# Sandwich-normalised transformer layer with causal attention and a ternary gated FFN

A Trainium2 kernel in Tile, and a series of changes to it. Each change is traced through the code, then its result is given.

The attention part walks 32 heads as `n` (two batches, eight head pairs, `j` for the head in a pair), and for each head eight query tiles `i`. TensorE computes scores into `ps_s`, VectorE and ScalarE do the softmax, and DMA transposes turn the probabilities as two 16-bit halves that `join` writes back into `pt` tiles. `values` multiplies them with V into `zs`, and `output_units` adds the output projection of each pair into `acc`. Projections of the next pair (seven products with pre-added blocks), row statistics and the mean absolute weights are slotted between the query tiles through `fill` and `side`, and weights are loaded at the head of a step. The FFN part builds ternary weights, splits activations into a high and a low part and accumulates in PSUM; the tile framework derives waits from tile accesses and from the slots of each pool's tags.

## The reference

~~~python
import numpy as np
import jax
import jax.numpy as jnp
def _softmax(x, axis=-1):
    return jax.nn.softmax(x, axis=axis)
def _gelu(x):
    return jax.nn.gelu(x, approximate=True)
def _silu(x):
    return jax.nn.silu(x)
def _sigmoid(x):
    return jax.nn.sigmoid(x)
def _layernorm(x, axis=-1, eps=1e-05):
    m = jnp.mean(x, axis=axis, keepdims=True)
    v = jnp.var(x, axis=axis, keepdims=True)
    return (x - m) / jnp.sqrt(v + eps)
def _scatter_add(tgt, idx, src, axis=0):
    return tgt.at[idx].add(src)
def _segment_sum(src, seg, n):
    return jax.ops.segment_sum(src, seg, n)
kernel_name = 'mk_sandwich_d1_jaxref_r4_ddaa05'
def setup_inputs(seed: int=0):
    np.random.seed(seed)
    _w = jnp.asarray
    def _L0_attn_setup():
        import jax, jax.numpy as jnp
        import numpy as np
        import math
        D_MODEL = 512
        N_HEADS = 16
        D_HEAD = 128
        BATCH = 2
        SEQ = 512
        key = jax.random.key(seed)
        ks = jax.random.split(key, 5)
        std = 0.02
        x = jax.random.normal(ks[0], (BATCH, SEQ, D_MODEL), dtype=jnp.float32)
        W_Q = std * jax.random.normal(ks[1], (N_HEADS, D_HEAD, D_MODEL), dtype=jnp.float32)
        W_K = std * jax.random.normal(ks[2], (N_HEADS, D_HEAD, D_MODEL), dtype=jnp.float32)
        W_V = std * jax.random.normal(ks[3], (N_HEADS, D_HEAD, D_MODEL), dtype=jnp.float32)
        W_O = std * jax.random.normal(ks[4], (N_HEADS, D_MODEL, D_HEAD), dtype=jnp.float32)
        return {'x': x, 'W_Q': W_Q, 'W_K': W_K, 'W_V': W_V, 'W_O': W_O}
    _L0_attn_in = _L0_attn_setup()
    def _L0_ffn_setup():
        import jax, jax.numpy as jnp
        import numpy as np
        D_MODEL = 512
        HIDDEN = int(2 * D_MODEL * 4 / 3)
        def ternary_quant(w):
            s = jnp.mean(jnp.abs(w))
            q = jnp.clip(jnp.round(w / s), -1.0, 1.0) * s
            return w + jax.lax.stop_gradient(q - w)
        key = jax.random.key(seed)
        k0, k1, k2, k3 = jax.random.split(key, 4)
        x = jax.random.normal(k0, (4, 1024, D_MODEL), dtype=jnp.float32)
        std_in = 1.0 / np.sqrt(D_MODEL)
        std_h = 1.0 / np.sqrt(HIDDEN)
        w1 = jax.random.uniform(k1, (HIDDEN, D_MODEL), jnp.float32, -std_in, std_in)
        w3 = jax.random.uniform(k2, (HIDDEN, D_MODEL), jnp.float32, -std_in, std_in)
        w2 = jax.random.uniform(k3, (D_MODEL, HIDDEN), jnp.float32, -std_h, std_h)
        return {'x': x, 'w1': w1, 'w3': w3, 'w2': w2}
    _L0_ffn_in = _L0_ffn_setup()
    _d = {'L0_attn_x': _L0_attn_in['x'], 'L0_attn_W_Q': _L0_attn_in['W_Q'], 'L0_attn_W_K': _L0_attn_in['W_K'], 'L0_attn_W_V': _L0_attn_in['W_V'], 'L0_attn_W_O': _L0_attn_in['W_O'], 'L0_ffn_w1': _L0_ffn_in['w1'], 'L0_ffn_w3': _L0_ffn_in['w3'], 'L0_ffn_w2': _L0_ffn_in['w2']}
    _x0 = _d['L0_attn_x']
    _d['L0_attn_x'] = jax.random.normal(jax.random.fold_in(jax.random.key(seed), 1), (2, 1024, 512), dtype=_x0.dtype)
    del _x0
    return _d
def reference(L0_attn_x, L0_attn_W_Q, L0_attn_W_K, L0_attn_W_V, L0_attn_W_O, L0_ffn_w1, L0_ffn_w3, L0_ffn_w2):
    def _L0_attn_ref(x, W_Q, W_K, W_V, W_O):
        import jax, jax.numpy as jnp
        import numpy as np
        import math
        D_MODEL = 512
        N_HEADS = 16
        D_HEAD = 128
        BATCH = 2
        SEQ = 512
        d_head = W_Q.shape[1]
        seq_len = x.shape[1]
        scale = 1.0 / math.sqrt(d_head)
        q = jnp.einsum('bsd,hed->bhse', x, W_Q)
        k = jnp.einsum('bsd,hed->bhse', x, W_K)
        v = jnp.einsum('bsd,hed->bhse', x, W_V)
        scores = jnp.einsum('bhse,bhme->bhsm', q, k) * scale
        causal = jnp.triu(jnp.ones((seq_len, seq_len), dtype=bool), k=1)
        scores = jnp.where(causal, jnp.float32(-1000000000.0), scores)
        pattern = jax.nn.softmax(scores, axis=-1)
        z = jnp.einsum('bhsm,bhme->bhse', pattern, v)
        out = jnp.einsum('bhse,hde->bsd', z, W_O)
        return out
    def _L0_ffn_ref(x, w1, w3, w2):
        import jax, jax.numpy as jnp
        import numpy as np
        D_MODEL = 512
        HIDDEN = int(2 * D_MODEL * 4 / 3)
        def ternary_quant(w):
            s = jnp.mean(jnp.abs(w))
            q = jnp.clip(jnp.round(w / s), -1.0, 1.0) * s
            return w + jax.lax.stop_gradient(q - w)
        w1q = ternary_quant(w1)
        w3q = ternary_quant(w3)
        w2q = ternary_quant(w2)
        h1 = jnp.einsum('bsd,hd->bsh', x, w1q)
        h3 = jnp.einsum('bsd,hd->bsh', x, w3q)
        g = jax.nn.silu(h1) * h3
        return jnp.einsum('bsh,dh->bsd', g, w2q)
    x = L0_attn_x
    x = x + _layernorm(_L0_attn_ref(_layernorm(x, axis=-1), L0_attn_W_Q, L0_attn_W_K, L0_attn_W_V, L0_attn_W_O), axis=-1)
    x = x + _layernorm(_L0_ffn_ref(_layernorm(x, axis=-1), L0_ffn_w1, L0_ffn_w3, L0_ffn_w2), axis=-1)
    return x
_drawn_inputs = setup_inputs
def setup_inputs(seed=0):
    import zlib
    import numpy as np
    out = dict(_drawn_inputs(seed))
    spreads = {}
    factors = {}
    for name, (base, spread) in spreads.items():
        noise = np.random.default_rng([zlib.crc32(name.encode()), seed]).standard_normal(out[name].shape)
        drawn = base * np.exp(spread * noise) if base else spread * noise
        out[name] = jnp.asarray(drawn.astype(out[name].dtype))
    for name, factor in factors.items():
        out[name] = (out[name] * factor).astype(out[name].dtype)
    return out
~~~

## The kernel

This version passes the check below.

~~~python
from contextlib import ExitStack
import concourse.bass as bass
import concourse.tile as tile
from concourse import mybir
from concourse.bass import ds, ts
from concourse.masks import make_identity
from concourse._compat import with_exitstack
FP = mybir.dt.float32
FR = mybir.dt.float32r
U16 = mybir.dt.uint16
AF = mybir.ActivationFunctionType
ALU = mybir.AluOpType
AX = mybir.AxisListType
PSUM = bass.MemoryType.PSUM
P = 128
EPS = 1e-5
MASKED = -1.0e9
KEPT = 3.0e38
@with_exitstack
def sandwich_kernel(
    ctx: ExitStack,
    tc: tile.TileContext,
    x: bass.AP,
    wq: bass.AP,
    wk: bass.AP,
    wv: bass.AP,
    wo: bass.AP,
    w1: bass.AP,
    w3: bass.AP,
    w2: bass.AP,
    out: bass.AP,
):
    nc = tc.nc
    B, S, D = x.shape
    NP = wq.shape[0]
    F = w1.shape[1]
    NC = D // P
    NT = S // P
    QB = 512
    QT = QB // P
    TB = 512
    NF = (F + P - 1) // P
    FL = F - (NF - 1) * P
    FC = 455
    NS = F // FC
    assert NS * FC == F and B == 2 and S == 2 * TB and NC == 4
    SCALE = 1.0 / float(P) ** 0.5
    const = ctx.enter_context(tc.tile_pool(name="const", bufs=1))
    ident = const.tile([P, P], FP, name="ident")
    make_identity(nc, ident)
    causal = const.tile([P, P], FP, name="causal")
    nc.gpsimd.memset(causal, KEPT)
    nc.gpsimd.affine_select(
        out=causal, in_=causal, compare_op=ALU.is_ge, fill=MASKED,
        base=0, pattern=[[-1, P]], channel_multiplier=1,
    )
    ones = const.tile([P, P], FP, name="ones")
    nc.gpsimd.memset(ones, 1.0)
    eps = const.tile([P, 1], FP, name="eps")
    nc.gpsimd.memset(eps, EPS)
    keep = ctx.enter_context(tc.tile_pool(name="keep", bufs=1))
    acc = keep.tile([P, NT, D], FP, name="acc")
    scales = [keep.tile([P, 3], FP, name=f"scales{k}") for k in range(3)]
    mv_in = [keep.tile([P, NT, 2], FP, name=f"mv_in{b}") for b in range(B)]
    mv_mid = [keep.tile([P, NT, 2], FP, name=f"mv_mid{b}") for b in range(B)]
    r_mid = [keep.tile([P, NT], FP, name=f"r_mid{b}") for b in range(B)]
    small = ctx.enter_context(tc.tile_pool(name="small", bufs=4))
    xblocks = ctx.enter_context(tc.tile_pool(name="xblocks", bufs=8))
    dram = ctx.enter_context(
        tc.tile_pool(name="dram", bufs=1, space=bass.MemoryType.DRAM)
    )
    mid0 = dram.tile([S, D], FP, name="mid0")
    def row_stats(mv, src):
        st = small.tile([P, nc.vector.BN_STATS_DIM], FP, name="bnst")
        nc.vector.bn_stats(out=st, in_=src)
        nc.vector.bn_aggr(out=mv, in_=st)
    def reciprocal_std(mv, n, r=None):
        if r is None:
            r = small.tile([P, n], FP, name="rstd", tag=f"rstd{n}")
        nc.scalar.activation(r, mv[:, :, 1], AF.Sqrt, bias=eps)
        nc.vector.reciprocal(r, r)
        return r
    def normalise(dst, src, mv, r, t):
        nc.vector.tensor_scalar(
            dst, src, mv[:, t, 0:1], r[:, t : t + 1], ALU.subtract, ALU.mult
        )
    def pieces(k):
        if k < 2:
            w = (w1, w3)[k]
            return [
                (w[ts(c, P), ts(j, FC)], P, FC) for c in range(NC) for j in range(NS)
            ]
        return [
            (w2[ds(c * P, P if c < NF - 1 else FL), :], P if c < NF - 1 else FL, D)
            for c in range(NF)
        ]
    def mean_abs_units(k, pool, psum_pool):
        todo = pieces(k)
        part = keep.tile([P, len(todo)], FP, name=f"part{k}")
        def one(n):
            src, rows, cols = todo[n]
            if n == 0:
                nc.gpsimd.memset(part, 0.0)
            raw = pool.tile([P, D], FP, name="xt")
            nc.sync.dma_start(raw[:rows, :cols], src)
            nc.vector.tensor_reduce(
                part[:rows, n : n + 1], raw[:rows, :cols], axis=AX.X, op=ALU.add,
                apply_absolute_value=True,
            )
        def last():
            tot = small.tile([P, 1], FP, name="wtot")
            nc.vector.tensor_reduce(tot, part, axis=AX.X, op=ALU.add)
            ps = psum_pool.tile([P, 512], FP, name="tr")
            nc.tensor.matmul(ps[:, 0:1], lhsT=ones, rhs=tot, start=True, stop=True)
            for i, f in enumerate((0.5, -0.5, 1.0)):
                nc.vector.tensor_scalar(
                    scales[k][:, i : i + 1], ps[:, 0:1], 1.0 / (D * F), f,
                    ALU.mult, ALU.mult,
                )
        return [lambda n=n: one(n) for n in range(len(todo))] + [last]
    def ternary(dst, w, sc, tmp):
        nc.gpsimd.tensor_scalar(tmp, w, sc[:, 1:2], None, ALU.is_lt)
        nc.vector.scalar_tensor_tensor(dst, w, sc[:, 0:1], tmp, ALU.is_gt, ALU.subtract)
    split = {}
    def split_unit(b, tb, t, stage, psum_pool, tag):
        if t == 0:
            split[b, tb] = [xblocks.tile([P, 2, TB], FR, name="xb") for _ in range(4)]
        bl = split[b, tb]
        tt = tb * QT + t
        xt = stage.tile([P, D], FP, name="xt")
        if b == 0:
            nc.sync.dma_start(xt, mid0[ts(tt, P), :])
            src = xt
        else:
            src = acc[:, tt, :]
        normalise(xt, src, mv_mid[b], r_mid[b], tt)
        ps = psum_pool.tile([P, NC, P], FP, name="trx", tag=tag)
        for c in range(NC):
            nc.tensor.transpose(ps[:, c, :], xt[:, ts(c, P)], ident)
        for h in range(2):
            hi, lo = bl[h][:, :, ts(t, P)], bl[2 + h][:, :, ts(t, P)]
            nc.scalar.copy(hi, ps[:, 2 * h : 2 * h + 2, :])
            nc.vector.tensor_tensor(lo, ps[:, 2 * h : 2 * h + 2, :], hi, ALU.subtract)
    with ExitStack() as att:
        ppool = att.enter_context(tc.tile_pool(name="p", bufs=2))
        wpool = att.enter_context(tc.tile_pool(name="w", bufs=6))
        cpool = att.enter_context(tc.tile_pool(name="c", bufs=2))
        qkpool = att.enter_context(tc.tile_pool(name="qk", bufs=2))
        vpool = att.enter_context(tc.tile_pool(name="v", bufs=2))
        hpool = att.enter_context(tc.tile_pool(name="half", bufs=2))
        htpool = att.enter_context(tc.tile_pool(name="halfT", bufs=4))
        ptpool = att.enter_context(tc.tile_pool(name="pt", bufs=2))
        zpool = att.enter_context(tc.tile_pool(name="z", bufs=2))
        tpool = att.enter_context(tc.tile_pool(name="t", bufs=3))
        xpool = att.enter_context(tc.tile_pool(name="x", bufs=3))
        ps_s = att.enter_context(tc.tile_pool(name="ps_s", bufs=2, space=PSUM))
        ps_t = att.enter_context(tc.tile_pool(name="ps_t", bufs=1, space=PSUM))
        ps_m = att.enter_context(tc.tile_pool(name="ps_m", bufs=3, space=PSUM))
        xs, blocks, r_in = {}, {}, {}
        def stats_unit(b, t):
            if b == 0:
                xt = acc[:, t, :]
            else:
                xt = xpool.tile([P, D], FP, name="xt")
            nc.sync.dma_start(xt, x[b, ts(t, P), :])
            row_stats(mv_in[b][:, t, :], xt)
        def std_unit(b, t0, n):
            if b not in r_in:
                r_in[b] = keep.tile([P, NT], FP, name=f"r_in{b}")
            reciprocal_std(mv_in[b][:, t0 : t0 + n, :], n, r_in[b][:, t0 : t0 + n])
        def block_unit(b, t):
            k, tl = divmod(t, QT)
            if tl == 0:
                blocks[b, k] = [xblocks.tile([P, 2, TB], FP, name="xb") for _ in range(2)]
            if b == 0:
                src = xt = acc[:, t, :]
            else:
                src = xt = xpool.tile([P, D], FP, name="xt")
                nc.sync.dma_start(xt, x[b, ts(t, P), :])
            normalise(xt, src, mv_in[b], r_in[b], t)
            ps = ps_t.tile([P, NC, P], FP, name="tr")
            for c in range(NC):
                nc.tensor.transpose(ps[:, c, :], xt[:, ts(c, P)], ident)
            for j in range(2):
                dst = blocks[b, k][j][:, :, ts(tl, P)]
                if b == 0 and j == 1:
                    nc.vector.tensor_copy(dst, ps[:, 2 * j : 2 * j + 2, :])
                else:
                    nc.scalar.copy(dst, ps[:, 2 * j : 2 * j + 2, :])
        def sums_unit(b):
            eng = nc.vector if b == 0 else nc.gpsimd
            (b11, b21), (b12, b22) = blocks[b, 0], blocks[b, 1]
            t1, t2, t3, t4 = (xblocks.tile([P, 2, TB], FP, name="xb") for _ in range(4))
            eng.tensor_tensor(t1, b12, b11, ALU.subtract)
            eng.tensor_tensor(t2, b22, t1, ALU.subtract)
            eng.tensor_tensor(t3, b22, b12, ALU.subtract)
            eng.tensor_tensor(t4, b21, t2, ALU.subtract)
            xs[b] = [b11, b21, b22, t4, t1, t2, t3]
        weights = {}
        def load_weight(kind, pr):
            w = wpool.tile([P, NC, 2 * P], FP, name="w_sb")
            if kind == 3:
                nc.sync.dma_start(w, wo[pr].rearrange("p h (c d) -> p (h c) d", c=2))
                weights[kind, pr] = w.rearrange("p (h c) d -> p h (c d)", h=2)
                return
            nc.sync.dma_start(w, (wq, wk, wv)[kind][pr])
            a11, a12 = w[:, 0:2, 0:P], w[:, 2:4, 0:P]
            a21, a22 = w[:, 0:2, P : 2 * P], w[:, 2:4, P : 2 * P]
            sums = cpool.tile([P, 4, 2, P], FP, name="sums")
            s1, s2, s3, s4 = (sums[:, k] for k in range(4))
            nc.gpsimd.tensor_tensor(s1, a21, a22, ALU.add)
            nc.gpsimd.tensor_tensor(s2, s1, a11, ALU.subtract)
            nc.gpsimd.tensor_tensor(s3, a11, a21, ALU.subtract)
            nc.gpsimd.tensor_tensor(s4, a12, s2, ALU.subtract)
            weights[kind, pr] = [a11, a12, s4, a22, s1, s2, s3]
        proj = {}
        def project_units(g, kind):
            b, pr = divmod(g, NP)
            held = {}
            def product(n, ps, start):
                a, bb = weights[kind, pr][n - 1], xs[b][n - 1]
                for c in range(2):
                    if kind < 2:
                        nc.tensor.matmul(
                            ps, lhsT=a[:, c, :], rhs=bb[:, c, :],
                            start=start and c == 0, stop=True, skip_group_check=True,
                        )
                        continue
                    for t in range(QT):
                        nc.tensor.matmul(
                            ps[:, ts(t, P)], lhsT=bb[:, c, ts(t, P)], rhs=a[:, c, :],
                            start=start and c == 0 and t == 0, stop=True,
                            skip_group_check=True,
                        )
            scale = SCALE if kind == 0 else 1.0
            def part(i, k):
                if kind < 2:
                    return proj[g, kind][:, i, ts(k, TB)]
                return proj[g, kind][:, ts(k, QT), ts(i, P)]
            def shaped(ps):
                return ps if kind < 2 else ps.rearrange("p (t e) -> p t e", t=QT)
            def copy(dst, ps):
                if kind == 0:
                    nc.scalar.mul(dst, ps, SCALE)
                else:
                    nc.scalar.copy(dst, ps)
            def keep_copy(name, ps):
                held[name] = tpool.tile([P, TB], FP, name="held")
                copy(held[name], ps)
            def plus(dst, ps, name):
                other = shaped(held[name])
                if kind == 0:
                    nc.vector.scalar_tensor_tensor(
                        dst, shaped(ps), SCALE, other, ALU.mult, ALU.add
                    )
                else:
                    nc.vector.tensor_tensor(dst, shaped(ps), other, ALU.add)
            def u1():
                if kind < 2:
                    proj[g, kind] = qkpool.tile([P, 2, S], FP, name=("q", "k")[kind])
                else:
                    proj[g, kind] = vpool.tile([P, NT, 2 * P], FP, name="v_sb")
                held["x"] = ps_m.tile([P, TB], FP, name="mm")
                product(1, held["x"], True)
                keep_copy("p1", held["x"])
            def u2():
                held["y"] = ps_m.tile([P, TB], FP, name="mm")
                product(2, held["y"], True)
                plus(part(0, 0), held["y"], "p1")
            def u3():
                product(6, held["x"], False)
                keep_copy("u2", held["x"])
            def u4():
                product(5, held["y"], True)
                keep_copy("p5", held["y"])
            def u5():
                product(7, held["x"], False)
                plus(part(1, 1), held["x"], "p5")
            def u6():
                product(3, held["y"], False)
                plus(part(0, 1), held["y"], "u2")
            def u7():
                product(4, held["x"], False)
                copy(part(1, 0), shaped(held["x"]))
            return [u1, u2, u3, u4, u5, u6, u7]
        zs = {}
        def output_units(g):
            b, pr = divmod(g, NP)
            def unit(t):
                ps = ps_m.tile([P, TB], FP, name="mm")
                for j in range(2):
                    nc.tensor.matmul(
                        ps, lhsT=zs[g][:, j, ts(t, P)], rhs=weights[3, pr][:, j, :],
                        start=(j == 0), stop=(j == 1),
                    )
                if pr == 0:
                    nc.vector.tensor_copy(acc[:, t, :], ps)
                else:
                    nc.vector.tensor_tensor(acc[:, t, :], ps, acc[:, t, :], ALU.add)
            return [lambda t=t: unit(t) for t in range(NT)]
        def scores(n, i):
            g, j = divmod(n, 2)
            qT, kT = proj[g, 0][:, j, :], proj[g, 1][:, j, :]
            L = (i + 1) * P
            s_ps = ps_s.tile([P, S], FP, name="s_ps")
            for k0 in range(0, L, 512):
                kl = min(512, L - k0)
                nc.tensor.matmul(
                    s_ps[:, ds(k0, kl)], lhsT=qT[:, ts(i, P)], rhs=kT[:, ds(k0, kl)],
                    start=True, stop=True,
                )
            nc.vector.tensor_tensor(
                s_ps[:, ts(i, P)], s_ps[:, ts(i, P)], causal, ALU.min
            )
            nm = small.tile([P, 1], FP, name="nm")
            nc.vector.tensor_reduce(
                nm, s_ps[:, :L], axis=AX.X, op=ALU.max, negate=True
            )
            p_sb = ppool.tile([P, S], FP, name="p_sb")
            rs = small.tile([P, 1], FP, name="rs")
            nc.scalar.activation(
                p_sb[:, :L], s_ps[:, :L], AF.Exp, bias=nm, accum_out=rs
            )
            ri = small.tile([P, 1], FP, name="ri")
            nc.vector.reciprocal(ri, rs)
            nc.vector.tensor_scalar(p_sb[:, :L], p_sb[:, :L], ri, None, ALU.mult)
            words = p_sb.bitcast(U16).rearrange("p (k two) -> p k two", two=2)
            turned = []
            for k, engine in ((0, "scalar"), (1, "gpsimd")):
                half = hpool.tile([P, S], U16, name="half", tag=f"half{k}")
                if engine == "scalar":
                    nc.scalar.copy(half[:, :L], words[:, :L, k])
                else:
                    nc.gpsimd.tensor_copy(half[:, :L], words[:, :L, k])
                halfT = htpool.tile([P, NT, P], U16, name="halfT", tag=f"halfT{k}")
                nc.sync.dma_start_transpose(halfT[:, 0 : i + 1, :], half[:, :L])
                turned.append(halfT)
            return turned
        pts = {}
        def join(i, turned):
            qb, il = divmod(i, QT)
            if il == 0:
                pts[qb] = [
                    ptpool.tile([P, QT, QB], FP, name="pt") for _ in range(qb + 1)
                ]
            for g in range(qb + 1):
                m = min(QT, i + 1 - g * QT)
                words = pts[qb][g].bitcast(U16).rearrange(
                    "p t (q two) -> p t q two", two=2
                )
                for k in range(2):
                    nc.vector.tensor_copy(
                        words[:, 0:m, ts(il, P), k],
                        turned[k][:, g * QT : g * QT + m, :],
                    )
        def values(n, qb):
            g, j = divmod(n, 2)
            if j == 0 and qb == 0:
                zs[g] = zpool.tile([P, 2, S], FP, name="zT")
            ps = ps_m.tile([P, TB], FP, name="mm")
            last = (qb + 1) * QT - 1
            for kt in range(last + 1):
                c0 = max(0, kt - qb * QT) * P
                nc.tensor.matmul(
                    ps[:, c0:QB],
                    lhsT=proj[g, 2][:, kt, ts(j, P)],
                    rhs=pts[qb][kt // QT][:, kt % QT, c0:QB],
                    start=(kt == 0),
                    stop=(kt == last),
                )
            nc.scalar.copy(zs[g][:, j, ts(qb, QB)], ps)
        def middle_units(b):
            mv = small.tile([P, NT, 2], FP, name="mv", tag="mv8")
            held = {}
            def first(t):
                row_stats(mv[:, t, :], acc[:, t, :])
                if t == NT - 1:
                    held["r"] = reciprocal_std(mv, NT)
            def second(t):
                xt = xpool.tile([P, D], FP, name="xt")
                nc.sync.dma_start(xt, x[b, ts(t, P), :])
                normalise(acc[:, t, :], acc[:, t, :], mv, held["r"], t)
                nc.vector.tensor_tensor(acc[:, t, :], acc[:, t, :], xt, ALU.add)
                row_stats(mv_mid[b][:, t, :], acc[:, t, :])
                if b == 0:
                    nc.sync.dma_start(mid0[ts(t, P), :], acc[:, t, :])
                if t == NT - 1:
                    reciprocal_std(mv_mid[b], NT, r_mid[b])
            return [lambda t=t: first(t) for t in range(NT)] + [
                lambda t=t: second(t) for t in range(NT)
            ]
        G = B * NP
        N = 2 * G
        for t in range(NT):
            stats_unit(0, t)
            if t % QT == QT - 1:
                std_unit(0, t + 1 - QT, QT)
        for kind in range(3):
            load_weight(kind, 0)
        for t in range(NT):
            block_unit(0, t)
        sums_unit(0)
        for kind in range(3):
            for u in project_units(0, kind):
                u()
        side = []
        for k in range(3):
            side += mean_abs_units(k, xpool, ps_t)
        side += [lambda t=t: stats_unit(1, t) for t in range(NT)]
        side += [lambda: std_unit(1, 0, NT)]
        order = [(n, i) for n in range(N) for i in range(NT)]
        live = {}
        def look(idx):
            if idx < len(order):
                live[order[idx]] = scores(*order[idx])
        AHEAD = 3
        for idx in range(AHEAD):
            look(idx)
        for n in range(N):
            g, j = divmod(n, 2)
            b, pr = divmod(g, NP)
            fill = [[], []]
            if j == 0:
                load_weight(3, pr)
                if g > 0:
                    fill[0] += output_units(g - 1)
                if g == NP - 1:
                    fill[0] += [lambda t=t: block_unit(1, t) for t in range(NT)]
                    fill[0] += [lambda: sums_unit(1)]
                if g + 1 < G:
                    load_weight(0, (g + 1) % NP)
                    fill[1] += project_units(g + 1, 0)
                if g == NP:
                    fill[1] += middle_units(0)
            else:
                if g + 1 < G:
                    load_weight(1, (g + 1) % NP)
                    fill[0] += project_units(g + 1, 1)
                    load_weight(2, (g + 1) % NP)
                    fill[1] += project_units(g + 1, 2)
                else:
                    fill[0] += [
                        lambda t=t: split_unit(0, 0, t, xpool, ps_t, "tr")
                        for t in range(QT)
                    ]
            for i in range(NT):
                todo = fill[i // QT]
                k = i % QT
                per = (len(todo) + QT - 1) // QT
                join(i, live.pop((n, i)))
                for u in todo[k * per : (k + 1) * per]:
                    u()
                look(n * NT + i + AHEAD)
                if i % QT == QT - 1:
                    values(n, i // QT)
                if i % 2 == 1 and side:
                    side.pop(0)()
        for u in output_units(G - 1):
            u()
        for u in middle_units(1):
            u()
    with ExitStack() as ffn:
        tpool = ffn.enter_context(tc.tile_pool(name="tern", bufs=1))
        rpool = ffn.enter_context(tc.tile_pool(name="r", bufs=4))
        gpool = ffn.enter_context(tc.tile_pool(name="g", bufs=3))
        spool = ffn.enter_context(tc.tile_pool(name="s", bufs=2))
        ypool = ffn.enter_context(tc.tile_pool(name="y", bufs=2))
        xpool = ffn.enter_context(tc.tile_pool(name="xf", bufs=4))
        ps_h = ffn.enter_context(tc.tile_pool(name="ps_h", bufs=2, space=PSUM))
        ps_y = ffn.enter_context(tc.tile_pool(name="ps_y", bufs=1, space=PSUM))
        t1 = [tpool.tile([P, NC, P], FR, name=f"t1_{f}") for f in range(NF)]
        t3 = [tpool.tile([P, NC, P], FR, name=f"t3_{f}") for f in range(NF)]
        t2 = [tpool.tile([P, D], FR, name=f"t2_{f}") for f in range(NF)]
        def ternary_in(f):
            fl = P if f < NF - 1 else FL
            for k, (w, t) in enumerate(((w1, t1), (w3, t3))):
                raw = rpool.tile([P, NC, P], FP, name="raw")
                nc.sync.dma_start(
                    raw[:, :, :fl],
                    w[:, ds(f * P, fl)].rearrange("(c p) f -> p c f", p=P),
                )
                tmp = rpool.tile([P, NC, P], FP, name="tmp")
                ternary(t[f][:, :, :fl], raw[:, :, :fl], scales[k], tmp[:, :, :fl])
        def ternary_out(f):
            fl = P if f < NF - 1 else FL
            raw = rpool.tile([P, D], FP, name="raw")
            nc.sync.dma_start(raw[:fl, :], w2[ds(f * P, fl), :])
            tmp = rpool.tile([P, D], FP, name="tmp")
            ternary(t2[f][:fl, :], raw[:fl, :], scales[2][:fl], tmp[:fl, :])
        gs, yps = {}, {}
        def hidden(b, tb, f):
            fl = P if f < NF - 1 else FL
            h1 = ps_h.tile([P, TB], FP, name="h1")
            h3 = ps_h.tile([P, TB], FP, name="h3")
            bl = split[b, tb]
            for ps, t in ((h1, t1[f]), (h3, t3[f])):
                for c in range(NC):
                    for k in range(2):
                        nc.tensor.matmul(
                            ps[:fl, :],
                            lhsT=t[:, c, :fl],
                            rhs=bl[2 * k + c // 2][:, c % 2, :],
                            start=(c == 0 and k == 0),
                            stop=(c == NC - 1 and k == 1),
                        )
            sl = spool.tile([P, TB], FP, name="sl")
            nc.scalar.activation(
                sl[:fl, :], h1[:fl, :], AF.Silu, scale=scales[0][:fl, 2:3]
            )
            g = spool.tile([P, TB], FP, name="g")
            nc.vector.scalar_tensor_tensor(
                g[:fl, :], h3[:fl, :], scales[1][:fl, 2:3], sl[:fl, :],
                ALU.mult, ALU.mult,
            )
            gh = gpool.tile([P, TB], FR, name="gh")
            nc.scalar.copy(gh[:fl, :], g[:fl, :])
            gl = gpool.tile([P, TB], FR, name="gl")
            nc.vector.tensor_tensor(gl[:fl, :], g[:fl, :], gh[:fl, :], ALU.subtract)
            gs[b, tb, f] = (gh, gl)
        def down(b, tb, f):
            fl = P if f < NF - 1 else FL
            if f == 0:
                yps[b, tb] = [ps_y.tile([P, D], FP, name=f"yp{t}") for t in range(QT)]
            for t in range(QT):
                for k, part in enumerate(gs[b, tb, f]):
                    nc.tensor.matmul(
                        yps[b, tb][t],
                        lhsT=part[:fl, ts(t, P)],
                        rhs=t2[f][:fl, :],
                        start=(f == 0 and k == 0),
                        stop=(f == NF - 1 and k == 1),
                    )
        def finish(b, tb):
            y = ypool.tile([P, QT, D], FP, name="y")
            mv = small.tile([P, QT, 2], FP, name="mvy", tag="mv4")
            for t in range(QT):
                nc.scalar.activation(
                    y[:, t, :], yps[b, tb][t], AF.Copy, scale=scales[2][:, 2:3]
                )
                row_stats(mv[:, t, :], y[:, t, :])
            r = reciprocal_std(mv, QT)
            for t in range(QT):
                tt = tb * QT + t
                normalise(y[:, t, :], y[:, t, :], mv, r, t)
                res = acc[:, tt, :]
                if b == 0:
                    res = xpool.tile([P, D], FP, name="res")
                    nc.sync.dma_start(res, mid0[ts(tt, P), :])
                nc.gpsimd.tensor_tensor(y[:, t, :], y[:, t, :], res, ALU.add)
                nc.sync.dma_start(out[b, ts(tt, P), :], y[:, t, :])
        steps = [(b, tb, f) for b in range(B) for tb in range(S // TB) for f in range(NF)]
        ternary_in(0)
        hidden(*steps[0])
        for n, (b, tb, f) in enumerate(steps):
            if n < NF:
                ternary_out(f)
                if f + 1 < NF:
                    ternary_in(f + 1)
            after = n // NF + 1
            if f in (2, 4, 6, 8) and after < len(steps) // NF:
                nb, ntb, _ = steps[after * NF]
                split_unit(nb, ntb, (f - 2) // 2, xpool, ps_h, "h1")
            if n + 1 < len(steps):
                hidden(*steps[n + 1])
            down(b, tb, f)
            if f == NF - 1:
                finish(b, tb)
def kernel(**inputs):
    import numpy as np
    import concourse.bacc as bacc
    from concourse.bass_utils import run_bass_kernel_spmd
    a = {k.replace("L0_", ""): np.asarray(v) for k, v in inputs.items()}
    x = a["attn_x"]
    H, E, D = a["attn_W_Q"].shape
    C = D // P
    def by_pair(w):
        w = w.reshape(H // 2, 2, E, C, P).transpose(0, 4, 3, 1, 2)
        return w.reshape(H // 2, P, C, 2 * E)
    arrays = {
        "x": x,
        "wq": by_pair(a["attn_W_Q"]),
        "wk": by_pair(a["attn_W_K"]),
        "wv": by_pair(a["attn_W_V"]),
        "wo": a["attn_W_O"].reshape(H // 2, 2, D, E).transpose(0, 3, 1, 2),
        "w1": a["ffn_w1"].T,
        "w3": a["ffn_w3"].T,
        "w2": a["ffn_w2"].T,
    }
    arrays = {k: np.ascontiguousarray(v) for k, v in arrays.items()}
    nc = bacc.Bacc("TRN2", target_bir_lowering=False, num_devices=1)
    args = [
        nc.dram_tensor(k, v.shape, mybir.dt.from_np(v.dtype), kind="ExternalInput").ap()
        for k, v in arrays.items()
    ]
    o = nc.dram_tensor("out", x.shape, FP, kind="ExternalOutput").ap()
    with tile.TileContext(nc) as tc:
        sandwich_kernel(tc, *args, o)
    r = run_bass_kernel_spmd(nc, [arrays], core_ids=[0])
    return r.results[0]["out"]
~~~

## The check

Each version is built for the chip and then run in the instruction-level simulator with its race detector on. The run must end, and the outputs must be finite and agree with the reference within bounds. A version can fail by a data race (a PSUM bank conflict among them), a semaphore race, a deadlock, NaN or inf, wrong values, a read of memory that it has not written, or a refusal by the build. The simulator fills memory that was never written with NaN and refuses most reads of bytes that still belong to an earlier tile. Tile gives a tile its slot at its first write; tiles of one tag take their slots in the order in which the code first writes them, while other ready work may be reordered; a deadlock over slots is found when the kernel is built.

## Change 1, to the kernel above

~~~diff
--- before.py
+++ after.py
@@ -110,7 +110,7 @@
         def last():
             tot = small.tile([P, 1], FP, name="wtot")
             nc.vector.tensor_reduce(tot, part, axis=AX.X, op=ALU.add)
-            ps = psum_pool.tile([P, 512], FP, name="tr")
+            ps = psum_pool.tile([P, 512], FP, name="tr", tag="mm")
             nc.tensor.matmul(ps[:, 0:1], lhsT=ones, rhs=tot, start=True, stop=True)
             for i, f in enumerate((0.5, -0.5, 1.0)):
                 nc.vector.tensor_scalar(
@@ -149,8 +149,8 @@
         vpool = att.enter_context(tc.tile_pool(name="v", bufs=2))
         hpool = att.enter_context(tc.tile_pool(name="half", bufs=2))
         htpool = att.enter_context(tc.tile_pool(name="halfT", bufs=4))
-        ptpool = att.enter_context(tc.tile_pool(name="pt", bufs=2))
-        zpool = att.enter_context(tc.tile_pool(name="z", bufs=2))
+        ptpool = att.enter_context(tc.tile_pool(name="pt", bufs=3))
+        zpool = att.enter_context(tc.tile_pool(name="z", bufs=1))
         tpool = att.enter_context(tc.tile_pool(name="t", bufs=3))
         xpool = att.enter_context(tc.tile_pool(name="x", bufs=3))
         ps_s = att.enter_context(tc.tile_pool(name="ps_s", bufs=2, space=PSUM))
@@ -325,33 +325,28 @@
             nc.vector.reciprocal(ri, rs)
             nc.vector.tensor_scalar(p_sb[:, :L], p_sb[:, :L], ri, None, ALU.mult)
             words = p_sb.bitcast(U16).rearrange("p (k two) -> p k two", two=2)
-            turned = []
-            for k, engine in ((0, "scalar"), (1, "gpsimd")):
-                half = hpool.tile([P, S], U16, name="half", tag=f"half{k}")
-                if engine == "scalar":
-                    nc.scalar.copy(half[:, :L], words[:, :L, k])
-                else:
-                    nc.gpsimd.tensor_copy(half[:, :L], words[:, :L, k])
-                halfT = htpool.tile([P, NT, P], U16, name="halfT", tag=f"halfT{k}")
-                nc.sync.dma_start_transpose(halfT[:, 0 : i + 1, :], half[:, :L])
-                turned.append(halfT)
-            return turned
+            half = hpool.tile([P, 2 * S], U16, name="half")
+            for k in range(2):
+                nc.gpsimd.tensor_copy(half[:, ds(k * L, L)], words[:, :L, k])
+            halfT = htpool.tile([P, 2 * NT, P], U16, name="halfT")
+            nc.sync.dma_start_transpose(halfT[:, 0 : 2 * (i + 1), :], half[:, : 2 * L])
+            return halfT
         pts = {}
-        def join(i, turned):
+        def join(n, i, turned):
             qb, il = divmod(i, QT)
             if il == 0:
-                pts[qb] = [
+                pts[n, qb] = [
                     ptpool.tile([P, QT, QB], FP, name="pt") for _ in range(qb + 1)
                 ]
             for g in range(qb + 1):
                 m = min(QT, i + 1 - g * QT)
-                words = pts[qb][g].bitcast(U16).rearrange(
+                words = pts[n, qb][g].bitcast(U16).rearrange(
                     "p t (q two) -> p t q two", two=2
                 )
                 for k in range(2):
                     nc.vector.tensor_copy(
                         words[:, 0:m, ts(il, P), k],
-                        turned[k][:, g * QT : g * QT + m, :],
+                        turned[:, ds(k * (i + 1) + g * QT, m), :],
                     )
         def values(n, qb):
             g, j = divmod(n, 2)
@@ -364,7 +359,7 @@
                 nc.tensor.matmul(
                     ps[:, c0:QB],
                     lhsT=proj[g, 2][:, kt, ts(j, P)],
-                    rhs=pts[qb][kt // QT][:, kt % QT, c0:QB],
+                    rhs=pts[n, qb][kt // QT][:, kt % QT, c0:QB],
                     start=(kt == 0),
                     stop=(kt == last),
                 )
@@ -405,11 +400,12 @@
                 u()
         side = []
         for k in range(3):
-            side += mean_abs_units(k, xpool, ps_t)
+            side += mean_abs_units(k, xpool, ps_m)
         side += [lambda t=t: stats_unit(1, t) for t in range(NT)]
         side += [lambda: std_unit(1, 0, NT)]
         order = [(n, i) for n in range(N) for i in range(NT)]
         live = {}
+        ready = []
         def look(idx):
             if idx < len(order):
                 live[order[idx]] = scores(*order[idx])
@@ -440,21 +436,26 @@
                     fill[1] += project_units(g + 1, 2)
                 else:
                     fill[0] += [
-                        lambda t=t: split_unit(0, 0, t, xpool, ps_t, "tr")
+                        lambda t=t: split_unit(0, 0, t, xpool, ps_m, "mm")
                         for t in range(QT)
                     ]
             for i in range(NT):
                 todo = fill[i // QT]
                 k = i % QT
                 per = (len(todo) + QT - 1) // QT
-                join(i, live.pop((n, i)))
-                for u in todo[k * per : (k + 1) * per]:
+                for u in todo[k * per : k * per + 2]:
+                    u()
+                if ready:
+                    values(*ready.pop())
+                for u in todo[k * per + 2 : (k + 1) * per]:
                     u()
                 look(n * NT + i + AHEAD)
+                join(n, i, live.pop((n, i)))
                 if i % QT == QT - 1:
-                    values(n, i // QT)
+                    ready.append((n, i // QT))
                 if i % 2 == 1 and side:
                     side.pop(0)()
+        values(*ready.pop())
         for u in output_units(G - 1):
             u()
         for u in middle_units(1):
~~~

The two probability halves now share one `half` tile and one DMA transpose, `values` is deferred through `ready` to the next iteration, `join` follows `look`, `last` allocates from `ps_m` under "mm", and the `pt` and `z` buffer counts change. Two things are to be checked: whether every `output_units` call reads `zs` columns that `values` has already written, and whether each `pt` slot is free when `join` first writes it.

`fill[0]` of step `n = 2g`, `g > 0`, holds the eight units of `output_units(g - 1)`, so `per` is 2; at `g = 7` it holds 17 units and `per` is 5. When the step begins, only `values(2g - 1, 1)` is outstanding, which fills `zs[g - 1][:, 1, 512:1024]`. At `i = 0` it runs behind `todo[k * per : k * per + 2]`, units 0 and 1, which read columns 0 to 255 from the two `qb = 0` calls. Units 4 to 7 follow it in both cases. The next `zT` is first written at `i = 4`, behind all eight readers, so one `z` buffer serves.

`join` first writes one `pt` tile at `i = 0` and two at `i = 4`. `values(n, 0)` reads the first at `i = 4`, and `values(n, 1)` reads the pair at the next step's `i = 0`, each ahead of `join`. At most two tiles await a reader, against three slots. Since `look` now stands ahead of `join`, up to four `halfT` tiles await theirs, which is that pool's `bufs=4`.

In step 31 four `split_unit` calls give `per = 1`, so three run twice; each rewrites identical data.

Verdict: it passes the check.

Result: the version passed the check.

## Change 2, on top of change 1

This one passes the check and is taken as given; some later changes start from it.

~~~diff
--- before.py
+++ after.py
@@ -154,8 +154,7 @@
         tpool = att.enter_context(tc.tile_pool(name="t", bufs=3))
         xpool = att.enter_context(tc.tile_pool(name="x", bufs=3))
         ps_s = att.enter_context(tc.tile_pool(name="ps_s", bufs=2, space=PSUM))
-        ps_t = att.enter_context(tc.tile_pool(name="ps_t", bufs=1, space=PSUM))
-        ps_m = att.enter_context(tc.tile_pool(name="ps_m", bufs=3, space=PSUM))
+        ps_m = att.enter_context(tc.tile_pool(name="ps_m", bufs=4, space=PSUM))
         xs, blocks, r_in = {}, {}, {}
         def stats_unit(b, t):
             if b == 0:
@@ -178,7 +177,7 @@
                 src = xt = xpool.tile([P, D], FP, name="xt")
                 nc.sync.dma_start(xt, x[b, ts(t, P), :])
             normalise(xt, src, mv_in[b], r_in[b], t)
-            ps = ps_t.tile([P, NC, P], FP, name="tr")
+            ps = ps_m.tile([P, NC, P], FP, name="tr", tag="mm")
             for c in range(NC):
                 nc.tensor.transpose(ps[:, c, :], xt[:, ts(c, P)], ident)
             for j in range(2):
@@ -204,6 +203,9 @@
                 weights[kind, pr] = w.rearrange("p (h c) d -> p h (c d)", h=2)
                 return
             nc.sync.dma_start(w, (wq, wk, wv)[kind][pr])
+            weights[kind, pr] = w
+        def sum_weight(kind, pr):
+            w = weights[kind, pr]
             a11, a12 = w[:, 0:2, 0:P], w[:, 2:4, 0:P]
             a21, a22 = w[:, 0:2, P : 2 * P], w[:, 2:4, P : 2 * P]
             sums = cpool.tile([P, 4, 2, P], FP, name="sums")
@@ -338,16 +340,17 @@
                 pts[n, qb] = [
                     ptpool.tile([P, QT, QB], FP, name="pt") for _ in range(qb + 1)
                 ]
+            halves = turned[:, 0 : 2 * (i + 1), :].rearrange(
+                "p (k t) q -> p t k q", k=2
+            )
             for g in range(qb + 1):
                 m = min(QT, i + 1 - g * QT)
                 words = pts[n, qb][g].bitcast(U16).rearrange(
-                    "p t (q two) -> p t q two", two=2
+                    "p t (q k) -> p t k q", k=2
                 )
-                for k in range(2):
-                    nc.vector.tensor_copy(
-                        words[:, 0:m, ts(il, P), k],
-                        turned[:, ds(k * (i + 1) + g * QT, m), :],
-                    )
+                nc.vector.tensor_copy(
+                    words[:, 0:m, :, ts(il, P)], halves[:, ds(g * QT, m)]
+                )
         def values(n, qb):
             g, j = divmod(n, 2)
             if j == 0 and qb == 0:
@@ -392,6 +395,8 @@
                 std_unit(0, t + 1 - QT, QT)
         for kind in range(3):
             load_weight(kind, 0)
+        for kind in range(3):
+            sum_weight(kind, 0)
         for t in range(NT):
             block_unit(0, t)
         sums_unit(0)
@@ -404,6 +409,7 @@
         side += [lambda t=t: stats_unit(1, t) for t in range(NT)]
         side += [lambda: std_unit(1, 0, NT)]
         order = [(n, i) for n in range(N) for i in range(NT)]
+        fetch = {(0, 0): 0, (0, 4): 1, (1, 0): 2}
         live = {}
         ready = []
         def look(idx):
@@ -430,9 +436,7 @@
                     fill[1] += middle_units(0)
             else:
                 if g + 1 < G:
-                    load_weight(1, (g + 1) % NP)
                     fill[0] += project_units(g + 1, 1)
-                    load_weight(2, (g + 1) % NP)
                     fill[1] += project_units(g + 1, 2)
                 else:
                     fill[0] += [
@@ -440,6 +444,8 @@
                         for t in range(QT)
                     ]
             for i in range(NT):
+                if (j, i) in fetch and g + 1 < G:
+                    load_weight(fetch[j, i], (g + 1) % NP)
                 todo = fill[i // QT]
                 k = i % QT
                 per = (len(todo) + QT - 1) // QT
@@ -453,6 +459,8 @@
                 join(n, i, live.pop((n, i)))
                 if i % QT == QT - 1:
                     ready.append((n, i // QT))
+                if (j, i - 2) in fetch and g + 1 < G:
+                    sum_weight(fetch[j, i - 2], (g + 1) % NP)
                 if i % 2 == 1 and side:
                     side.pop(0)()
         values(*ready.pop())
~~~

## Change 3, on top of change 2

~~~diff
--- before.py
+++ after.py
@@ -430,7 +430,6 @@
                     fill[0] += [lambda t=t: block_unit(1, t) for t in range(NT)]
                     fill[0] += [lambda: sums_unit(1)]
                 if g + 1 < G:
-                    load_weight(0, (g + 1) % NP)
                     fill[1] += project_units(g + 1, 0)
                 if g == NP:
                     fill[1] += middle_units(0)
~~~

The `load_weight(0, (g + 1) % NP)` call at the head of each even step is removed, leaving kind 0 to the `fetch` table. Two things are to be checked: whether `fetch` loads kind 0 for every following group before `sum_weight` and `project_units` use it, and whether the new sequence of `w_sb` tiles keeps each `wo` tile intact until `output_units` has read it.

`fetch` maps `(0, 0)` to kind 0, and the guard is `g + 1 < G`, so steps 0, 2, up to 28 load kind 0 for groups 1 to 15. Group 0 is loaded by `for kind in range(3)` ahead of the loop. In each such step the load stands at `i = 0`, `sum_weight` at `i = 2`, and `project_units(g + 1, 0)` is `fill[1]`, which starts at `i = 4`. All three use `(g + 1) % NP` as the pair, so the list is ready when `product` indexes it.

The `w_sb` sequence per group is now `wo`, kind 0, kind 1, kind 2. The `wo` tile of group `g` is written at the head of step `2g` and read by the eight units in `i = 0` to `i = 3` of step `2g + 2`. Behind it come three projection tiles, the next `wo`, and one kind-0 tile at `i = 0`: five tiles, which with itself fill six slots. The seventh, kind 1, is loaded at `i = 4`, when all eight readers stand earlier in the code.

Verdict: it passes the check.

Result: the version passed the check.

## Change 4, on top of change 2

~~~diff
--- before.py
+++ after.py
@@ -149,12 +149,13 @@
         vpool = att.enter_context(tc.tile_pool(name="v", bufs=2))
         hpool = att.enter_context(tc.tile_pool(name="half", bufs=2))
         htpool = att.enter_context(tc.tile_pool(name="halfT", bufs=4))
-        ptpool = att.enter_context(tc.tile_pool(name="pt", bufs=3))
-        zpool = att.enter_context(tc.tile_pool(name="z", bufs=1))
+        ptpool = att.enter_context(tc.tile_pool(name="pt", bufs=2))
+        zpool = att.enter_context(tc.tile_pool(name="z", bufs=2))
         tpool = att.enter_context(tc.tile_pool(name="t", bufs=3))
         xpool = att.enter_context(tc.tile_pool(name="x", bufs=3))
         ps_s = att.enter_context(tc.tile_pool(name="ps_s", bufs=2, space=PSUM))
-        ps_m = att.enter_context(tc.tile_pool(name="ps_m", bufs=4, space=PSUM))
+        ps_t = att.enter_context(tc.tile_pool(name="ps_t", bufs=1, space=PSUM))
+        ps_m = att.enter_context(tc.tile_pool(name="ps_m", bufs=3, space=PSUM))
         xs, blocks, r_in = {}, {}, {}
         def stats_unit(b, t):
             if b == 0:
@@ -430,7 +431,6 @@
                     fill[0] += [lambda t=t: block_unit(1, t) for t in range(NT)]
                     fill[0] += [lambda: sums_unit(1)]
                 if g + 1 < G:
-                    load_weight(0, (g + 1) % NP)
                     fill[1] += project_units(g + 1, 0)
                 if g == NP:
                     fill[1] += middle_units(0)
~~~

The `pt` and `z` pools go back to two buffers each, `ps_t` is declared again with `ps_m` at three, and the kind-0 `load_weight` outside `fetch` is removed. Two things are to be checked: whether two `pt` slots suffice for `join` and the deferred `values`, and whether three "mm" slots suffice for `project_units`, `values`, `block_unit` and `last` together.

`join(n, 0)` first writes one `pt` tile, and `join(n, 4)` first writes two. At `i = 4` the line `values(*ready.pop())` reads the single tile before `join` in the same iteration. The pair is read by `values(n, 1)` at `i = 0` of the next step, again before `join`. At most two `pt` tiles await a reader, and each reuse waits only on matmuls placed earlier, so two slots suffice.

`block_unit`, `last` and the step-31 `split_unit` calls all draw on `ps_m` under "mm", so `ps_t` receives no tile. `ps_s` needs four banks and `ps_m` three. `project_units` holds `held["x"]` and `held["y"]`, two slots, in `fill[1]` of even steps and both lists of odd steps. Inside the loop `block_unit` and `output_units` run in `fill[0]` of even steps, after `u7`. Inside a projection window only `values` and `last` take a further "mm" tile, as in step 3: `values(2, 1)` at `i = 0`, `last` at `i = 1`. Each takes the third slot and is read by the instructions right behind it, so the slot comes back.

Verdict: it passes the check.

Result: the version passed the check.

## Change 5, on top of change 1

~~~diff
--- before.py
+++ after.py
@@ -154,8 +154,7 @@
         tpool = att.enter_context(tc.tile_pool(name="t", bufs=3))
         xpool = att.enter_context(tc.tile_pool(name="x", bufs=3))
         ps_s = att.enter_context(tc.tile_pool(name="ps_s", bufs=2, space=PSUM))
-        ps_t = att.enter_context(tc.tile_pool(name="ps_t", bufs=1, space=PSUM))
-        ps_m = att.enter_context(tc.tile_pool(name="ps_m", bufs=3, space=PSUM))
+        ps_m = att.enter_context(tc.tile_pool(name="ps_m", bufs=4, space=PSUM))
         xs, blocks, r_in = {}, {}, {}
         def stats_unit(b, t):
             if b == 0:
@@ -178,7 +177,7 @@
                 src = xt = xpool.tile([P, D], FP, name="xt")
                 nc.sync.dma_start(xt, x[b, ts(t, P), :])
             normalise(xt, src, mv_in[b], r_in[b], t)
-            ps = ps_t.tile([P, NC, P], FP, name="tr")
+            ps = ps_m.tile([P, NC, P], FP, name="tr", tag="mm")
             for c in range(NC):
                 nc.tensor.transpose(ps[:, c, :], xt[:, ts(c, P)], ident)
             for j in range(2):
~~~

The `ps_t` pool is dropped, `ps_m` grows from three buffers to four, and `block_unit` takes its transpose tile from `ps_m` under the tag "mm". Two things are to be checked: whether every former user of `ps_t` now names a pool that exists and fits its tile, and whether four "mm" slots serve `block_unit`, `project_units`, `output_units` and `values` without a circular wait.

Three users drew on `ps_t` or its tag "tr" in the original code. `block_unit` now names `ps_m` with `tag="mm"`. In the version it starts from, `mean_abs_units` already receives `ps_m`, with `tag="mm"` in `last`, and the step-31 `split_unit` calls pass `ps_m, "mm"`. Each tile is 512 fp32 per partition, one bank. `ps_m` therefore has one tag with four slots, four banks, beside the four of `ps_s`: eight.

Only `project_units` keeps slots across units: `held["x"]` and `held["y"]`. Its seven units finish inside one list, and no two projections share a list, so at most two slots are held. Two remain for tiles that are read directly: `output_units` adds its tile into `acc`, `values` and `block_unit` copy theirs out, `last` scales its into `scales`.

The copies of `block_unit(1, t)` in step 14 need `xb` slots of `xs[0]`, whose last reader is `project_units(7, 2)` in step 13. Every wait on an "mm" or "xb" slot points to earlier code, so no circle closes.

Verdict: it passes the check.

Result: the version passed the check.

## Change 6, on top of change 5

~~~diff
--- before.py
+++ after.py
@@ -442,7 +442,7 @@
                 todo = fill[i // QT]
                 k = i % QT
                 per = (len(todo) + QT - 1) // QT
-                for u in todo[k * per : k * per + 2]:
+                for u in todo[k * per : (k + 1) * per]:
                     u()
                 if ready:
                     values(*ready.pop())
~~~

The first loop over `todo`, ahead of the deferred `values` call, now runs up to `(k + 1) * per` instead of `k * per + 2`; the second loop is untouched. Two things are to be checked: whether the two loops together call each unit exactly once for every value of `per`, and whether each `output_units` unit reads only `zs` columns that `values` has already written.

For lists of seven or eight units `per` is 2 and the second slice is empty; for the four `split_unit` calls `per` is 1 and it is empty too. At `g = 7`, step 14, `fill[0]` has 8 + 8 + 1 = 17 units and `per` is 5. There the first loop runs units 0 to 4 at `i = 0`, and `todo[k * per + 2 : (k + 1) * per]` runs units 2 to 4 again. An output unit with `pr = 6` adds into `acc`, so these repeats count three products twice, and unit 7 is repeated likewise at `i = 1`.

Before that repetition comes the read. Unit 4 takes `zs[6][:, 1, ts(4, P)]`, columns 512 to 639. Their only writer is `values(13, 1)`, still in `ready` and called behind the first loop. `z` has one buffer, so these bytes still belong to the `zT` tile of group 5. The simulator refuses the matmul's read.

Step 14 is the first with `per` above 2, and its first loop precedes the second, so this fault is met first. A chip would multiply old numbers there.

Verdict: it reads memory that it has not written, or goes out of bounds.

Result: the version read memory that it had not written, or went out of bounds.

~~~text
RuntimeError: Attempt to read data for sbuf tensor zT_3882 (id: 893) accessed memory that's potentially conflicting with
  - zT_3330 (line 353, id: 762)
~~~
